# A change to a kernel

A Trainium2 kernel in Tile for eight cores. Each change is traced through the code before it is run; then its result is given, and at the end why.

## The inputs

From the reference program:

~~~python
kernel_name = 'mk_conv_seq_d1_conv_nchw512_d5b107'
_drawn_inputs = setup_float32
def setup_float32(seed: int = 0):
    np.random.seed(seed)
    _w = jnp.asarray
    def _rec_inputs():
        import jax
        import jax.numpy as jnp
        _gk = jax.random.key(0)
        x = 7.22e-05 + 1 * jax.random.normal(jax.random.fold_in(_gk, 1), (16, 512, 32, 32), jnp.float32)
        return x
    x = _rec_inputs()
    def _L0_conv_setup():
        import jax, jax.numpy as jnp
        import numpy as np
        NUM_HEADS = 8
        NUM_GROUPS = 32
        EPS = 1e-05
        def group_norm(x, scale, bias):
            b, c, t = x.shape
            xg = x.reshape(b, NUM_GROUPS, c // NUM_GROUPS, t)
            mean = xg.mean(axis=(2, 3), keepdims=True)
            var = xg.var(axis=(2, 3), keepdims=True)
            xn = ((xg - mean) * jax.lax.rsqrt(var + EPS)).reshape(b, c, t)
            return xn * scale[None, :, None] + bias[None, :, None]
        key = jax.random.key(0)
        ks = jax.random.split(key, 3)
        b, c, h, w = (16, 512, 32, 32)
        x = jax.random.normal(ks[0], (b, c, h, w), dtype=jnp.float32)
        gn_scale = jnp.ones((c,), jnp.float32)
        gn_bias = jnp.zeros((c,), jnp.float32)
        w_qkv = jax.random.normal(ks[1], (3 * c, c), jnp.float32) * c ** (-0.5)
        b_qkv = jnp.zeros((3 * c,), jnp.float32)
        w_proj = jax.random.normal(ks[2], (c, c), jnp.float32) * c ** (-0.5)
        b_proj = jnp.zeros((c,), jnp.float32)
        return {'x': x, 'gn_scale': gn_scale, 'gn_bias': gn_bias, 'w_qkv': w_qkv, 'b_qkv': b_qkv, 'w_proj': w_proj, 'b_proj': b_proj}
    _L0_conv_all = _L0_conv_setup()
    _L0_conv_in = {k: v for k, v in _L0_conv_all.items() if k in ('gn_scale', 'gn_bias', 'w_qkv', 'b_qkv', 'w_proj', 'b_proj', )}
    del _L0_conv_all
    return {
        "x": x,
        "L0_conv_gn_scale": _L0_conv_in["gn_scale"],
        "L0_conv_gn_bias": _L0_conv_in["gn_bias"],
        "L0_conv_w_qkv": _L0_conv_in["w_qkv"],
        "L0_conv_b_qkv": _L0_conv_in["b_qkv"],
        "L0_conv_w_proj": _L0_conv_in["w_proj"],
        "L0_conv_b_proj": _L0_conv_in["b_proj"],
    }
def setup_float32(seed=0):
    import zlib
    import numpy as np
    out = dict(_drawn_inputs(seed))
    spreads = {'L0_conv_gn_scale': (1.0, 0.545),
     'L0_conv_gn_bias': (0.0, 0.1),
     'L0_conv_b_qkv': (0.0, 0.1),
     'L0_conv_b_proj': (0.0, 0.1)}
    factors = {}
    for name, (base, spread) in spreads.items():
        noise = np.random.default_rng([zlib.crc32(name.encode()), seed]).standard_normal(out[name].shape)
        drawn = base * np.exp(spread * noise) if base else spread * noise
        out[name] = jnp.asarray(drawn.astype(out[name].dtype))
    for name, factor in factors.items():
        out[name] = (out[name] * factor).astype(out[name].dtype)
    return out
def setup_inputs():
    return {k: jnp.asarray(v).astype(jnp.bfloat16) for k, v in setup_float32(0).items()}
~~~

## The kernel

This version passes the check below.

~~~python
import contextlib
import numpy as np
import concourse.bass as bass
from concourse import mybir
from concourse.masks import make_identity
from concourse.replica_groups import get_cc_xor_peer_info
BF = mybir.dt.bfloat16
F32 = mybir.dt.float32
ALU = mybir.AluOpType
ACT = mybir.ActivationFunctionType
ENG = mybir.EngineType
PSUM = bass.MemoryType.PSUM
NCORE = 8
IMG = 2
C = 512
T = 1024
CT = 4
NT = 8
NP = 4
EPS = 1e-5
ARMS = 512
ROUNDS = [(0, 0, 512, False), (0, 512, 512, False), (1, 0, 512, False), (1, 512, 256, True), (1, 768, 256, True)]
LO, HI = slice(0, 64), slice(64, 128)
HALF = (LO, HI)
def input_shard_spec():
    return {"x": (("core_a", "core_b", "hbm"), None, None, None)}
def sync_dep():
    return mybir.DependencyInfo(mybir.DependencyClass.Sync, mybir.DependencyReason.DATA)
def kernel(tc, ins, outs):
    nc = tc.nc
    x = ins["x"].rearrange("b c h w -> b c (h w)")
    wqkv, wproj = ins["L0_conv_w_qkv"], ins["L0_conv_w_proj"]
    out = outs[0].rearrange("b c h w -> b c (h w)")
    grp = np.kron(np.eye(8, dtype=np.float32), np.full((16, 16), 1.0 / 16, np.float32))
    grp_d = nc.inline_tensor(grp, name="grp_c")
    recv = nc.dram_tensor("recv_buf", [NCORE, IMG, C, T], BF)
    with contextlib.ExitStack() as st:
        pool = lambda *a, **k: st.enter_context(tc.tile_pool(*a, **k))
        const = pool(name="const", bufs=1)
        raw = pool(name="raw", bufs=1)
        big = pool(name="big", bufs=1)
        work = pool(name="work", bufs=2)
        ppool = pool(name="pp", bufs=8)
        opool = pool(name="op", bufs=1)
        ps_s = pool(name="ps_s", bufs=2, space=PSUM)
        ps_1 = pool(name="ps_1", bufs=1, space=PSUM)
        recv_sb = {r: opool.tile([128, NCORE - 1, CT, n], BF, name=f"recv_sb{r}")
                   for r, (_, _, n, sb) in enumerate(ROUNDS) if sb}
        cc = st.enter_context(tc.collective(
            replica_groups=[list(range(NCORE))],
            shared_outs=[recv[:, :, :, :]] + [t[:] for t in recv_sb.values()], sems=len(ROUNDS)))
        st.enter_context(tc.manual_schedule(engines={ENG.PE, ENG.Activation, ENG.DVE}))
        def relay(before, after):
            nop = nc.gpsimd.nop()
            tc.add_manual_dep(nop.ins, before.ins.name, sync_dep(), reason="row tiles share a bank")
            tc.add_manual_dep(after.ins, nop.ins.name, sync_dep(), reason="row tiles share a bank")
        x_sb = [big.tile([128, CT, T], BF, name=f"x{i}") for i in range(IMG)]
        xn = [big.tile([128, CT, T], BF, name=f"xn{i}") for i in range(IMG)]
        wq_raw = raw.tile([128, NP, 3, C], BF, name="wq_raw")
        wp_raw = raw.tile([128, CT, C], BF, name="wp_raw")
        ident_f = raw.tile([128, 128], F32, name="ident_f")
        warm = raw.tile([128, 512], BF, name="warm")
        grp_sb = const.tile([128, 128], F32, name="grp")
        gam = const.tile([128, CT], BF, name="gam")
        bet = const.tile([128, CT], BF, name="bet")
        bqk = const.tile([128, 2, NP], BF, name="bqk")
        bv = const.tile([128, 8, 64], BF, name="bv")
        bp = const.tile([128, CT], BF, name="bp")
        xv = [x[i].rearrange("(ct p) t -> p ct t", p=128) for i in range(IMG)]
        wv = wqkv.rearrange("(j two t d) c -> j two d t c", j=NP, two=2, t=3)
        bq_v = ins["L0_conv_b_qkv"].rearrange("(j two t d) -> two d t j", j=NP, two=2, t=3)
        def load_w(j, eng):
            for two in range(2):
                eng.dma_start(out=wq_raw[HALF[two], j], in_=wv[j, two])
        nc.vector.memset(warm[:], 0.0)
        for ct in range(CT):
            nc.sync.dma_start(out=x_sb[0][:, ct, :], in_=xv[0][:, ct, :])
        load_w(0, nc.sync)
        nc.sync.dma_start(out=grp_sb[:], in_=grp_d[:, :])
        load_w(1, nc.sync)
        make_identity(nc, ident_f[:])
        nc.gpsimd.dma_start(out=gam[:], in_=ins["L0_conv_gn_scale"].rearrange("(ct p) -> p ct", p=128))
        nc.gpsimd.dma_start(out=bet[:], in_=ins["L0_conv_gn_bias"].rearrange("(ct p) -> p ct", p=128))
        for two in range(2):
            for t in (1, 0):
                nc.gpsimd.dma_start(out=bqk[HALF[two], t, :], in_=bq_v[two, :, t])
        nc.gpsimd.dma_start(out=bv[:], in_=ins["L0_conv_b_qkv"].rearrange("(o h t d) -> t o h d", o=1, t=3, d=64)[2].to_broadcast([128, 8, 64]))
        load_w(2, nc.sync)
        nc.sync.dma_start(out=x_sb[1][:], in_=xv[1])
        load_w(3, nc.sync)
        nc.sync.dma_start(out=wp_raw[:], in_=wproj.rearrange("(ot p) c -> p ot c", p=128))
        nc.gpsimd.dma_start(out=bp[:], in_=ins["L0_conv_b_proj"].rearrange("(ct p) -> p ct", p=128))
        ident = const.tile([128, 128], BF, name="ident")
        nc.vector.tensor_copy(ident[:], ident_f[:])
        mhalf = const.tile([128, CT], F32, name="mhalf")
        nc.gpsimd.memset(mhalf[:], -0.5)
        wT = big.tile([128, CT, NP, 3, 128], BF, name="wT")
        wpT = big.tile([128, CT, C], BF, name="wpT")
        class Norm:
            def __init__(self, i):
                self.i = i
                self.st = work.tile([128, CT, 2, 6], F32, tag="st", name="st")
                self.mv = work.tile([128, CT, 2], F32, tag="mv", name="mv")
            def stats(self, ct, halves=(0, 1)):
                for hf in halves:
                    nc.vector.bn_stats(self.st[:, ct, hf, :], x_sb[self.i][:, ct, hf * 512:hf * 512 + 512])
            def moments(self, cts):
                for ct in cts:
                    nc.vector.bn_aggr(self.mv[:, ct, :], self.st[:, ct])
                sq = work.tile([128, CT], F32, tag="sq0", name="sq0")
                sl = slice(cts[0], cts[-1] + 1, max(1, cts[-1] - cts[0]) if len(cts) == 2 else 1)
                nc.vector.tensor_tensor(sq[:, sl], self.mv[:, sl, 0], self.mv[:, sl, 0], ALU.mult)
                nc.vector.tensor_tensor(self.mv[:, sl, 1], self.mv[:, sl, 1], sq[:, sl], ALU.add)
            def group(self, psum_tile):
                nc.tensor.matmul(psum_tile, lhsT=grp_sb[:], rhs=self.mv[:].rearrange("p a b -> p (a b)"), start=True, stop=True)
                self.g = work.tile([128, CT, 2], F32, tag="g", name="g")
                nc.vector.tensor_copy(self.g[:].rearrange("p a b -> p (a b)"), psum_tile)
                sq = work.tile([128, CT], F32, tag="sq", name="sq")
                var = work.tile([128, CT], F32, tag="var", name="var")
                nc.vector.tensor_tensor(sq[:], self.g[:, :, 0], self.g[:, :, 0], ALU.mult)
                nc.vector.scalar_tensor_tensor(var[:], self.g[:, :, 1], EPS, sq[:], ALU.add, ALU.subtract)
                self.rstd = work.tile([128, CT], F32, tag="rstd", name="rstd")
                nc.gpsimd.tensor_tensor(self.rstd[:], var[:], mhalf[:], ALU.pow)
            def affine(self):
                self.a = work.tile([128, CT], F32, tag="ga", name="ga")
                nc.vector.tensor_tensor(self.a[:], self.rstd[:], gam[:], ALU.mult)
                self.b = work.tile([128, CT], F32, tag="gb", name="gb")
                nc.vector.tensor_tensor(self.b[:], self.g[:, :, 0], self.a[:], ALU.mult)
                nc.vector.tensor_tensor(self.b[:], bet[:], self.b[:], ALU.subtract)
            def apply(self, ct, act=False):
                i = self.i
                if act:
                    nc.scalar.activation(xn[i][:, ct, :], x_sb[i][:, ct, :], ACT.Identity, bias=self.b[:, ct:ct + 1], scale=self.a[:, ct:ct + 1])
                else:
                    nc.vector.tensor_scalar(xn[i][:, ct, :], x_sb[i][:, ct, :], self.a[:, ct:ct + 1], self.b[:, ct:ct + 1], ALU.mult, ALU.add)
        q = [big.tile([128, NP, T], BF, name=f"q{i}") for i in range(IMG)]
        k = [big.tile([128, NP, T], BF, name=f"k{i}") for i in range(IMG)]
        vT = [big.tile([128, NT, 8, 66], BF, name=f"v{i}") for i in range(IMG)]
        attn = [big.tile([128, NT, 8, 64], BF, name=f"attn{i}") for i in range(IMG)]
        rden = const.tile([128, IMG, NT, 8], F32, name="rden")
        def one_bank(tag, shape, dt=F32, name="bank"):
            return ps_1.tile(shape, dt, tag=tag, name=name)
        def m_pair(shape, dt=F32, tag="m"):
            return [ps_1.tile(shape, dt, tag=f"{tag}{u}", name=f"{tag}{u}_ps") for u in range(2)]
        def warm_up(n):
            ps = one_bank("av1", [128, 512], name="warm_ps")
            for _ in range(n):
                nc.tensor.matmul(ps[:], lhsT=warm[:, 0:128], rhs=warm[:], start=True, stop=True)
        def w_tr_wide(j):
            ps = ps_s.tile([128, 3, CT, 128], BF, tag="s", name="ps_w")
            for t in (1, 0, 2):
                for ct in range(CT):
                    nc.tensor.transpose(ps[:, t, ct, :], wq_raw[:, j, t, ct * 128:ct * 128 + 128], ident[:])
            for t in (1, 0, 2):
                nc.scalar.copy(wT[:, :, j, t, :], ps[:, t])
        def evac_qk(i, typ, j, u, ps, act=False):
            dst = (q, k)[typ][i][:, j, u * 512:u * 512 + 512]
            if act:
                nc.scalar.activation(dst, ps[:], ACT.Identity, bias=bqk[:, typ, j:j + 1])
            else:
                nc.vector.tensor_scalar(dst, ps[:], bqk[:, typ, j:j + 1], None, ALU.add)
        def evac_v(i, j, u, ps):
            nc.vector.tensor_tensor(vT[i][:, 4 * u:4 * u + 4, 2 * j:2 * j + 2, 0:64],
                                    ps[:].rearrange("p s (h d) -> p s h d", d=64),
                                    bv[:, 2 * j:2 * j + 2, :].unsqueeze(1).to_broadcast([128, 4, 2, 64]), ALU.add)
        def qk_full(typ, u, tag, act):
            ps = one_bank(tag, [128, 512])
            for ct in range(CT):
                nc.tensor.matmul(ps[:], lhsT=wT[:, ct, 0, typ, :], rhs=xn[0][:, ct, u * 512:u * 512 + 512], start=ct == 0, stop=ct == CT - 1)
            evac_qk(0, typ, 0, u, ps, act)
        def v_full(u):
            ps = one_bank(f"m{u}", [128, 4, 128])
            for s in range(4):
                for ct in range(CT):
                    nc.tensor.matmul(ps[:, s, :], lhsT=xn[0][:, ct, (4 * u + s) * 128:(4 * u + s) * 128 + 128], rhs=wT[:, ct, 0, 2, :],
                                     start=(s == 0 and ct == 0), stop=(s == 3 and ct == CT - 1), skip_group_check=True)
            evac_v(0, 0, u, ps)
        class Swap:
            def __init__(self, shape, steps, evac, pre=None, tag="m"):
                self.shape, self.steps, self.evac, self.pre, self.tag = shape, steps, evac, pre, tag
                self.ps = None
            def phase(self, ph, part=0, parts=1):
                if ph == 0 and part == 0:
                    self.ps = m_pair(self.shape, tag=self.tag)
                    self.lists = [list(self.steps(u, self.ps[u])) for u in range(2)]
                n = len(self.lists[0])
                mm = None
                for idx in range(n * part // parts, n * (part + 1) // parts):
                    for hf in range(2):
                        u = hf ^ ph
                        o, lhsT, rhs = self.lists[u][idx]
                        mm = nc.tensor.matmul(o, lhsT=lhsT[HALF[hf]], rhs=rhs[HALF[hf]], start=(ph == 0 and idx == 0),
                                              stop=(ph == 1 and idx == n - 1), skip_group_check=True)
                        if ph == 1 and idx == 0 and hf == 0:
                            relay(self.last, mm)
                self.last = mm
                if ph == 1 and part == parts - 1:
                    for u in range(2):
                        self.evac(u, self.ps[u])
        def qk_task(i, typ, j):
            def steps(u, ps):
                for ct in range(CT):
                    yield ps[:], wT[:, ct, j, typ, :], xn[i][:, ct, u * 512:u * 512 + 512]
            return Swap([128, 512], steps, lambda u, ps: evac_qk(i, typ, j, u, ps))
        def v_task(i, j):
            def steps(u, ps):
                for s in range(4):
                    for ct in range(CT):
                        yield ps[:, s, :], xn[i][:, ct, (4 * u + s) * 128:(4 * u + s) * 128 + 128], wT[:, ct, j, 2, :]
            return Swap([128, 4, 128], steps, lambda u, ps: evac_v(i, j, u, ps))
        def tr_task(srcs, dst):
            def run():
                n = len(srcs)
                ps = m_pair([128, n, CT, 64], BF, tag="av")
                for a, src in enumerate(srcs):
                    for ct in range(CT):
                        for u in range(2):
                            nc.tensor.transpose(ps[u][:, a, ct, :], src[HALF[u], ct * 128:ct * 128 + 128], ident[HALF[u], HALF[u]])
                for u in range(2):
                    nc.vector.tensor_copy(dst(u), ps[u][:])
            return run
        def w_task(j):
            return tr_task([wq_raw[:, j, t] for t in range(3)], lambda u: wT[:, :, j, :, HALF[u]].rearrange("p ct t o -> p t ct o"))
        wp_task = tr_task([wp_raw[:, t] for t in range(CT)], lambda u: wpT[:].rearrange("p ct (t o) -> p t ct o", o=128)[:, :, :, HALF[u]])
        stage = {}
        attnT = {}
        pending = []
        def attn_tr(i, a):
            t = work.tile([128, CT, 2, 128], BF, tag="attnT", name="attnT")
            attnT[(i, a)] = t
            srcs = [attn[i][:, 2 * a + b].rearrange("p h d -> p (h d)") for b in range(2)]
            return tr_task(srcs, lambda u: t[:, :, :, HALF[u]].rearrange("p ct b t -> p b ct t"))
        def find_round(i, a):
            r = next(r for r, (ri, c0, n, _) in enumerate(ROUNDS) if ri == i and c0 <= a * 256 < c0 + n)
            if r not in stage:
                stage[r] = opool.tile([128, CT, ROUNDS[r][2]], BF, name=f"stage{r}")
            return r, a * 256 - ROUNDS[r][1]
        def proj_task(i, a):
            def steps(u, ps):
                for o in range(2):
                    for ct in range(CT):
                        yield ps[:, o, :], wpT[:, ct, (2 * u + o) * 128:(2 * u + o) * 128 + 128], attnT[(i, a)][:, ct].rearrange("p b t -> p (b t)")
            def evac(u, ps):
                r, off = find_round(i, a)
                for o in range(2):
                    ot = 2 * u + o
                    nc.vector.scalar_tensor_tensor(stage[r][:, ot, off:off + 256], ps[:, o, :], bp[:, ot:ot + 1],
                                                   x_sb[i][:, ot, a * 256:a * 256 + 256], ALU.add, ALU.add)
                if u == 1 and off + 256 == ROUNDS[r][2]:
                    pending.append(r)
            return Swap([128, 2, 256], steps, evac)
        def send(r):
            i, c0, n, sb = ROUNDS[r]
            nc.sync.dma_start(out=out[i].rearrange("(ot p) t -> p ot t", p=128)[:, :, c0:c0 + n], in_=stage[r][:])
            for arm in tc.SwitchCoreId([ENG.Pool, ENG.SP], n=ARMS):
                me = arm.logical % NCORE
                if me:
                    peer = get_cc_xor_peer_info(arm.logical, me, node_id_4=arm.node_id_4)
                    dst = recv_sb[r][:, me - 1] if sb else recv[me, i].rearrange("(ot p) t -> p ot t", p=128)[:, :, c0:c0 + n]
                    cc.remote_dma(dst, stage[r][:], remote_sem=cc.sems[r], pid=peer.peer_pid,
                                  routing_id=peer.peer_routing_id, dma_engine_mask=peer.peer_dma_mask)
                    continue
                inc = sum(bin(get_cc_xor_peer_info(arm.logical + s, s, node_id_4=arm.node_id_4).peer_dma_mask).count("1")
                          for s in range(1, NCORE))
                if r == 0:
                    cc.wait_entry_barrier(synchronizes=[recv[:, :, :, :]])
                if sb:
                    cc.wait_inc(cc.sems[r], inc, acquire=[recv_sb[r][:]])
                    for s in range(1, NCORE):
                        nc.sync.dma_start(out=out[IMG * s + i].rearrange("(ot p) t -> p ot t", p=128)[:, :, c0:c0 + n],
                                          in_=recv_sb[r][:, s - 1])
                else:
                    src = recv[1:NCORE, i, :, c0:c0 + n]
                    cc.wait_inc(cc.sems[r], inc, acquire=[src])
                    nc.sync.dma_start(out=out.rearrange("(r i) c t -> r i c t", i=IMG)[1:NCORE, i, :, c0:c0 + n], in_=src)
        order = [(0, j, a) for j in range(NP) for a in range(4)]
        order += [(1, j, a) for j in range(NP) for a in range(2)]
        order += [(1, j, a) for a in range(2, 4) for j in range(NP)]
        NG = len(order)
        N = 4 * NG
        P = {}
        AV = {}
        nxt = [0]
        def half(m):
            i, j, a = order[m // 4]
            return i, j, 2 * a + (m % 4) // 2, m % 2
        def s_next():
            m = nxt[0]
            nxt[0] += 1
            if m >= N:
                return
            i, j, tt, h = half(m)
            ps = ps_s.tile([128, 2, 4, 128], F32, tag="s", name="s_ps")
            for s in range(4):
                for u in range(2):
                    nc.tensor.matmul(ps[:, u, s, :], lhsT=k[i][HALF[u], j, (4 * h + s) * 128:(4 * h + s) * 128 + 128],
                                     rhs=q[i][HALF[u], j, tt * 128:tt * 128 + 128], start=s == 0, stop=s == 3, skip_group_check=True)
            P[m] = ppool.tile([128, 2, 4, 128], BF, tag="p", name="p")
            nc.scalar.activation(P[m][:], ps[:], ACT.Exp, scale=0.125)
        def av_run(g, seq):
            for hs, typ in seq:
                m = 4 * g + hs
                i, j, tt, h = half(m)
                mm = None
                for s in range(4):
                    for hf in range(2):
                        u = hf ^ typ
                        mm = nc.tensor.matmul(AV["ps"][u][:, hs // 2, :], lhsT=P[m][HALF[hf], u, s, :],
                                              rhs=vT[i][HALF[hf], 4 * h + s, 2 * j + u, 0:65],
                                              start=(hs == 0 and typ == 0 and s == 0), stop=(hs == 3 and typ == 0 and s == 3),
                                              skip_group_check=True)
                        if s == 0 and hf == 0 and typ != AV["typ"]:
                            relay(AV["mm"], mm)
                            AV["typ"] = typ
                AV["mm"] = mm
        def normalise(g):
            i, j, a = order[g]
            rd = [rden[:, i, 2 * a:2 * a + 2, 2 * j + u] for u in range(2)]
            for u in range(2):
                nc.vector.reciprocal(rd[u], AV["ps"][u][:, :, 64])
            for u in range(2):
                nc.vector.tensor_tensor(attn[i][:, 2 * a:2 * a + 2, 2 * j + u, :], AV["ps"][u][:, :, 0:64],
                                        rd[u].unsqueeze(2).to_broadcast([128, 2, 64]), ALU.mult)
        n0, n1 = Norm(0), Norm(1)
        junk = work.tile([128, T], BF, tag="junk", name="junk")
        n0.stats(0)
        n0.stats(2)
        nc.scalar.activation(junk[:], x_sb[0][:, 1, :], ACT.Square, scale=1.0 / 32, accum_out=n0.mv[:, 1, 1:2])
        nc.scalar.activation(junk[:], x_sb[0][:, 1, :], ACT.Identity, scale=1.0 / 1024, accum_out=n0.mv[:, 1, 0:1])
        n0.stats(3)
        n0.moments((0,))
        n0.moments((2, 3))
        warm_up(20)
        w_tr_wide(0)
        n0.group(one_bank("m0", [128, 2 * CT])[:])
        n0.affine()
        w_tr_wide(1)
        warm_up(6)
        for ct in range(CT):
            n0.apply(ct, act=ct == 3)
        for i in range(IMG):
            nc.gpsimd.memset(vT[i][:, :, :, 64:65], 1.0)
        qk_full(1, 0, "m0", False)
        qk_full(0, 0, "m1", True)
        qk_full(1, 1, "av0", False)
        s_next()
        qk_full(0, 1, "av1", False)
        s_next()
        v_full(0)
        v_full(1)
        s_next()
        qkv = lambda i, j: [qk_task(i, 1, j), qk_task(i, 0, j), v_task(i, j)]
        slots = []
        for i in range(IMG):
            for j in range(NP):
                if (i, j) != (0, 0):
                    slots += qkv(i, j)
        between = {}
        after_a = {}
        between[0] = w_task(2)
        between[1] = w_task(3)
        between[2] = wp_task
        for ct in range(CT):
            after_a[1 + ct] = lambda ct=ct: n1.stats(ct)
        def g1():
            n1.moments((0, 1, 2, 3))
            n1.group(one_bank("av0", [128, 2 * CT])[:])
        def g2():
            n1.affine()
            n1.apply(0)
            n1.apply(1)
        def g3():
            n1.apply(2)
            n1.apply(3)
        between[5] = g1
        after_a[6] = g2
        after_a[7] = g3
        done = {(0, a): 16 for a in range(4)}
        done.update({(1, 0): 24, (1, 1): 24, (1, 2): 28})
        for (i, a), g in done.items():
            g = max(g, len(slots))
            while len(slots) < g:
                slots.append(None)
            between[g - 1] = attn_tr(i, a)
            slots.append(proj_task(i, a))
        final = proj_task(1, 3)
        task = None
        for g in range(NG):
            if task:
                task.phase(1, 0, 2)
            s_next()
            if task:
                task.phase(1, 1, 2)
            if g in after_a:
                after_a[g]()
            AV["ps"] = m_pair([128, 2, 65], tag="av")
            AV["typ"] = 0
            av_run(g, [(0, 0), (1, 0)])
            s_next()
            av_run(g, [(0, 1), (1, 1), (2, 1), (3, 1)])
            s_next()
            av_run(g, [(2, 0), (3, 0)])
            normalise(g)
            task = slots[g] if g < len(slots) else None
            if task:
                task.phase(0)
            s_next()
            if g in between:
                between[g]()
            while pending:
                send(pending.pop(0))
        attn_tr(1, 3)()
        final.phase(0)
        final.phase(1)
        while pending:
            send(pending.pop(0))
~~~

## The check

Each version is built for the chip and then run in the instruction-level simulator with its race detector on. The run must end, and the outputs must be finite and agree with the reference within bounds. A version can fail by a data race, a semaphore race, a deadlock, NaN or inf, wrong values, a read of memory that it has not written, or a refusal by the build. The simulator fills memory that was never written with NaN and refuses most reads of bytes that still belong to an earlier tile. Tile gives a tile its slot at its first write; tiles of one tag take their slots in the order in which the code first writes them, while other ready work may be reordered; a deadlock over slots is found when the kernel is built.

## Change 1, to the kernel above

~~~diff
--- before.py
+++ after.py
@@ -20,6 +20,7 @@
 EPS = 1e-5
 ARMS = 512
 ROUNDS = [(0, 0, 512, False), (0, 512, 512, False), (1, 0, 512, False), (1, 512, 256, True), (1, 768, 256, True)]
+AHEAD = 12
 LO, HI = slice(0, 64), slice(64, 128)
 HALF = (LO, HI)
 def input_shard_spec():
@@ -40,7 +41,7 @@
         raw = pool(name="raw", bufs=1)
         big = pool(name="big", bufs=1)
         work = pool(name="work", bufs=2)
-        ppool = pool(name="pp", bufs=8)
+        ppool = pool(name="pp", bufs=AHEAD + 2)
         opool = pool(name="op", bufs=1)
         ps_s = pool(name="ps_s", bufs=2, space=PSUM)
         ps_1 = pool(name="ps_1", bufs=1, space=PSUM)
@@ -49,13 +50,13 @@
         cc = st.enter_context(tc.collective(
             replica_groups=[list(range(NCORE))],
             shared_outs=[recv[:, :, :, :]] + [t[:] for t in recv_sb.values()], sems=len(ROUNDS)))
-        st.enter_context(tc.manual_schedule(engines={ENG.PE, ENG.Activation, ENG.DVE}))
+        st.enter_context(tc.manual_schedule(engines={ENG.PE, ENG.Activation, ENG.DVE, ENG.Pool, ENG.SP}))
         def relay(before, after):
             nop = nc.gpsimd.nop()
             tc.add_manual_dep(nop.ins, before.ins.name, sync_dep(), reason="row tiles share a bank")
             tc.add_manual_dep(after.ins, nop.ins.name, sync_dep(), reason="row tiles share a bank")
         x_sb = [big.tile([128, CT, T], BF, name=f"x{i}") for i in range(IMG)]
-        xn = [big.tile([128, CT, T], BF, name=f"xn{i}") for i in range(IMG)]
+        xn = [big.tile([128, CT, T], BF, tag=("late" if i == 0 else "xn1"), name=f"xn{i}") for i in range(IMG)]
         wq_raw = raw.tile([128, NP, 3, C], BF, name="wq_raw")
         wp_raw = raw.tile([128, CT, C], BF, name="wp_raw")
         ident_f = raw.tile([128, 128], F32, name="ident_f")
@@ -127,16 +128,16 @@
                 self.b = work.tile([128, CT], F32, tag="gb", name="gb")
                 nc.vector.tensor_tensor(self.b[:], self.g[:, :, 0], self.a[:], ALU.mult)
                 nc.vector.tensor_tensor(self.b[:], bet[:], self.b[:], ALU.subtract)
-            def apply(self, ct, act=False):
+            def apply(self, ct, act=False, c=slice(0, T)):
                 i = self.i
                 if act:
-                    nc.scalar.activation(xn[i][:, ct, :], x_sb[i][:, ct, :], ACT.Identity, bias=self.b[:, ct:ct + 1], scale=self.a[:, ct:ct + 1])
+                    nc.scalar.activation(xn[i][:, ct, c], x_sb[i][:, ct, c], ACT.Identity, bias=self.b[:, ct:ct + 1], scale=self.a[:, ct:ct + 1])
                 else:
-                    nc.vector.tensor_scalar(xn[i][:, ct, :], x_sb[i][:, ct, :], self.a[:, ct:ct + 1], self.b[:, ct:ct + 1], ALU.mult, ALU.add)
+                    nc.vector.tensor_scalar(xn[i][:, ct, c], x_sb[i][:, ct, c], self.a[:, ct:ct + 1], self.b[:, ct:ct + 1], ALU.mult, ALU.add)
         q = [big.tile([128, NP, T], BF, name=f"q{i}") for i in range(IMG)]
         k = [big.tile([128, NP, T], BF, name=f"k{i}") for i in range(IMG)]
         vT = [big.tile([128, NT, 8, 66], BF, name=f"v{i}") for i in range(IMG)]
-        attn = [big.tile([128, NT, 8, 64], BF, name=f"attn{i}") for i in range(IMG)]
+        attn = [big.tile([128, NT, 8, 64], BF, name="attn0"), None]
         rden = const.tile([128, IMG, NT, 8], F32, name="rden")
         def one_bank(tag, shape, dt=F32, name="bank"):
             return ps_1.tile(shape, dt, tag=tag, name=name)
@@ -208,16 +209,19 @@
                     for ct in range(CT):
                         yield ps[:, s, :], xn[i][:, ct, (4 * u + s) * 128:(4 * u + s) * 128 + 128], wT[:, ct, j, 2, :]
             return Swap([128, 4, 128], steps, lambda u, ps: evac_v(i, j, u, ps))
-        def tr_task(srcs, dst):
+        def tr_task(srcs, dst, cts=range(CT), act=()):
             def run():
                 n = len(srcs)
-                ps = m_pair([128, n, CT, 64], BF, tag="av")
+                ps = m_pair([128, n, len(cts), 64], BF, tag="av")
                 for a, src in enumerate(srcs):
-                    for ct in range(CT):
+                    for c, ct in enumerate(cts):
                         for u in range(2):
-                            nc.tensor.transpose(ps[u][:, a, ct, :], src[HALF[u], ct * 128:ct * 128 + 128], ident[HALF[u], HALF[u]])
+                            nc.tensor.transpose(ps[u][:, a, c, :], src[HALF[u], ct * 128:ct * 128 + 128], ident[HALF[u], HALF[u]])
                 for u in range(2):
-                    nc.vector.tensor_copy(dst(u), ps[u][:])
+                    if u in act:
+                        nc.scalar.copy(dst(u), ps[u][:])
+                    else:
+                        nc.vector.tensor_copy(dst(u), ps[u][:])
             return run
         def w_task(j):
             return tr_task([wq_raw[:, j, t] for t in range(3)], lambda u: wT[:, :, j, :, HALF[u]].rearrange("p ct t o -> p t ct o"))
@@ -225,15 +229,19 @@
         stage = {}
         attnT = {}
         pending = []
-        def attn_tr(i, a):
-            t = work.tile([128, CT, 2, 128], BF, tag="attnT", name="attnT")
-            attnT[(i, a)] = t
-            srcs = [attn[i][:, 2 * a + b].rearrange("p h d -> p (h d)") for b in range(2)]
-            return tr_task(srcs, lambda u: t[:, :, :, HALF[u]].rearrange("p ct b t -> p b ct t"))
+        def attn_tr(i, a, cts=range(CT), act=()):
+            def run():
+                if (i, a) not in attnT:
+                    attnT[(i, a)] = work.tile([128, CT, 2, 128], BF, tag="attnT", name="attnT")
+                t = attnT[(i, a)]
+                srcs = [attn[i][:, 2 * a + b].rearrange("p h d -> p (h d)") for b in range(2)]
+                tr_task(srcs, lambda u: t[:, cts[0]:cts[-1] + 1, :, HALF[u]].rearrange("p ct b t -> p b ct t"), cts, act)()
+            return run
         def find_round(i, a):
             r = next(r for r, (ri, c0, n, _) in enumerate(ROUNDS) if ri == i and c0 <= a * 256 < c0 + n)
             if r not in stage:
-                stage[r] = opool.tile([128, CT, ROUNDS[r][2]], BF, name=f"stage{r}")
+                flat = opool.tile([128, CT * 512], BF, tag="stage", bufs=2, name="stage")
+                stage[r] = flat[:, 0:CT * ROUNDS[r][2]].rearrange("p (ct t) -> p ct t", ct=CT)
             return r, a * 256 - ROUNDS[r][1]
         def proj_task(i, a):
             def steps(u, ps):
@@ -251,13 +259,13 @@
             return Swap([128, 2, 256], steps, evac)
         def send(r):
             i, c0, n, sb = ROUNDS[r]
-            nc.sync.dma_start(out=out[i].rearrange("(ot p) t -> p ot t", p=128)[:, :, c0:c0 + n], in_=stage[r][:])
+            nc.sync.dma_start(out=out[i].rearrange("(ot p) t -> p ot t", p=128)[:, :, c0:c0 + n], in_=stage[r])
             for arm in tc.SwitchCoreId([ENG.Pool, ENG.SP], n=ARMS):
                 me = arm.logical % NCORE
                 if me:
                     peer = get_cc_xor_peer_info(arm.logical, me, node_id_4=arm.node_id_4)
                     dst = recv_sb[r][:, me - 1] if sb else recv[me, i].rearrange("(ot p) t -> p ot t", p=128)[:, :, c0:c0 + n]
-                    cc.remote_dma(dst, stage[r][:], remote_sem=cc.sems[r], pid=peer.peer_pid,
+                    cc.remote_dma(dst, stage[r], remote_sem=cc.sems[r], pid=peer.peer_pid,
                                   routing_id=peer.peer_routing_id, dma_engine_mask=peer.peer_dma_mask)
                     continue
                 inc = sum(bin(get_cc_xor_peer_info(arm.logical + s, s, node_id_4=arm.node_id_4).peer_dma_mask).count("1")
@@ -274,22 +282,35 @@
                     cc.wait_inc(cc.sems[r], inc, acquire=[src])
                     nc.sync.dma_start(out=out.rearrange("(r i) c t -> r i c t", i=IMG)[1:NCORE, i, :, c0:c0 + n], in_=src)
         order = [(0, j, a) for j in range(NP) for a in range(4)]
-        order += [(1, j, a) for j in range(NP) for a in range(2)]
-        order += [(1, j, a) for a in range(2, 4) for j in range(NP)]
+        order += [(1, j, a) for j in range(2) for a in range(3)]
+        order += [(1, j, a) for j in range(2, NP) for a in range(2)]
+        order += [(1, j, 2) for j in range(2, NP)] + [(1, j, 3) for j in range(NP)]
         NG = len(order)
         N = 4 * NG
         P = {}
         AV = {}
         nxt = [0]
+        done = [0]
         def half(m):
             i, j, a = order[m // 4]
             return i, j, 2 * a + (m % 4) // 2, m % 2
-        def s_next():
+        clock = [0.0]
+        exp_end = {-2: 0.0, -1: 0.0}
+        have = {(0, 0): 0.0}
+        def pe(ns):
+            clock[0] += ns
+        def s_next(extra=False):
             m = nxt[0]
-            nxt[0] += 1
-            if m >= N:
+            if m >= N or m - done[0] > AHEAD:
                 return
             i, j, tt, h = half(m)
+            if have[(i, j)] > clock[0] and m - done[0] > 4:
+                return
+            if extra and exp_end[m - 2] + 60 > clock[0]:
+                return
+            nxt[0] += 1
+            clock[0] = max(clock[0], exp_end[m - 2] + 60) + 264
+            exp_end[m] = max(exp_end[m - 1], clock[0] + 180) + 960
             ps = ps_s.tile([128, 2, 4, 128], F32, tag="s", name="s_ps")
             for s in range(4):
                 for u in range(2):
@@ -313,6 +334,7 @@
                             relay(AV["mm"], mm)
                             AV["typ"] = typ
                 AV["mm"] = mm
+                pe(132)
         def normalise(g):
             i, j, a = order[g]
             rd = [rden[:, i, 2 * a:2 * a + 2, 2 * j + u] for u in range(2)]
@@ -324,11 +346,11 @@
         n0, n1 = Norm(0), Norm(1)
         junk = work.tile([128, T], BF, tag="junk", name="junk")
         n0.stats(0)
+        n0.moments((0,))
         n0.stats(2)
         nc.scalar.activation(junk[:], x_sb[0][:, 1, :], ACT.Square, scale=1.0 / 32, accum_out=n0.mv[:, 1, 1:2])
         nc.scalar.activation(junk[:], x_sb[0][:, 1, :], ACT.Identity, scale=1.0 / 1024, accum_out=n0.mv[:, 1, 0:1])
         n0.stats(3)
-        n0.moments((0,))
         n0.moments((2, 3))
         warm_up(20)
         w_tr_wide(0)
@@ -336,8 +358,9 @@
         n0.affine()
         w_tr_wide(1)
         warm_up(6)
-        for ct in range(CT):
-            n0.apply(ct, act=ct == 3)
+        for hf in range(2):
+            for ct in range(CT):
+                n0.apply(ct, act=ct == 3, c=slice(hf * 512, hf * 512 + 512))
         for i in range(IMG):
             nc.gpsimd.memset(vT[i][:, :, :, 64:65], 1.0)
         qk_full(1, 0, "m0", False)
@@ -349,19 +372,21 @@
         v_full(0)
         v_full(1)
         s_next()
-        qkv = lambda i, j: [qk_task(i, 1, j), qk_task(i, 0, j), v_task(i, j)]
+        W = {(i, j): [qk_task(i, 1, j), qk_task(i, 0, j), v_task(i, j)] for i in range(IMG) for j in range(NP)}
         slots = []
-        for i in range(IMG):
-            for j in range(NP):
-                if (i, j) != (0, 0):
-                    slots += qkv(i, j)
-        between = {}
-        after_a = {}
-        between[0] = w_task(2)
-        between[1] = w_task(3)
-        between[2] = wp_task
-        for ct in range(CT):
-            after_a[1 + ct] = lambda ct=ct: n1.stats(ct)
+        for ij in [(0, 1), (0, 2), (0, 3), (1, 0), (1, 1)]:
+            slots += [(t, ij if n == 1 else None) for n, t in enumerate(W[ij])]
+        PJ = lambda i, a: (proj_task(i, a), None)
+        (k2, q2, v2), (k3, q3, v3) = W[(1, 2)], W[(1, 3)]
+        slots += [(k2, None), PJ(0, 0), PJ(0, 1), (q2, (1, 2)), (v2, None), (k3, None), (q3, (1, 3)), (v3, None),
+                  PJ(0, 2), PJ(0, 3), None, PJ(1, 0), PJ(1, 1), PJ(1, 2)]
+        slots += [None] * (NG - len(slots))
+        have = {ij: 1e12 for ij in W}
+        have[(0, 0)] = 0.0
+        between = {0: w_task(2), 1: w_task(3), 2: wp_task}
+        after_a = {1 + ct: (lambda ct=ct: n1.stats(ct)) for ct in range(CT)}
+        for g, t in [(15, (0, 0)), (16, (0, 1)), (22, (0, 2)), (23, (0, 3)), (25, (1, 0)), (26, (1, 1)), (27, (1, 2))]:
+            between[g] = attn_tr(*t)
         def g1():
             n1.moments((0, 1, 2, 3))
             n1.group(one_bank("av0", [128, 2 * CT])[:])
@@ -375,42 +400,91 @@
         between[5] = g1
         after_a[6] = g2
         after_a[7] = g3
-        done = {(0, a): 16 for a in range(4)}
-        done.update({(1, 0): 24, (1, 1): 24, (1, 2): 28})
-        for (i, a), g in done.items():
-            g = max(g, len(slots))
-            while len(slots) < g:
-                slots.append(None)
-            between[g - 1] = attn_tr(i, a)
-            slots.append(proj_task(i, a))
-        final = proj_task(1, 3)
+        F = {"typ": 0}
+        def f_steps(u, srcs):
+            for o in range(2):
+                ot = 2 * u + o
+                for c in srcs:
+                    if c == "x":
+                        yield F["ps"][u][:, o, :], ident, x_sb[1][:, ot, 768:1024]
+                    else:
+                        yield F["ps"][u][:, o, :], wpT[:, c, ot * 128:ot * 128 + 128], attnT[(1, 3)][:, c].rearrange("p b t -> p (b t)")
+        def f_phase(typ, srcs, first=False):
+            if first:
+                F["ps"] = m_pair([128, 2, 256])
+            lists = [list(f_steps(u, srcs)) for u in range(2)]
+            mm = None
+            for idx in range(len(lists[0])):
+                for hf in range(2):
+                    u = hf ^ typ
+                    o, lhsT, rhs = lists[u][idx]
+                    mm = nc.tensor.matmul(o, lhsT=lhsT[HALF[hf]], rhs=rhs[HALF[hf]], start=first and idx == 0, stop=False, skip_group_check=True)
+                    if idx == 0 and hf == 0 and typ != F["typ"]:
+                        relay(F["last"], mm)
+                        F["typ"] = typ
+            F["last"] = mm
+            pe(132 * len(lists[0]))
+        filler = {(NG - 2, 0): lambda: f_phase(0, ("x", 0, 1), first=True), (NG - 2, 1): lambda: f_phase(1, ("x", 0, 1)),
+                  (NG - 1, 0): lambda: f_phase(1, (2,)), (NG - 1, 1): lambda: f_phase(0, (2,))}
+        between[NG - 3] = attn_tr(1, 3, range(2))
+        between[NG - 2] = attn_tr(1, 3, range(2, 3))
         task = None
+        clock[0] = exp_end[2] - 1500
         for g in range(NG):
+            if order[g][0] == 1 and attn[1] is None:
+                attn[1] = big.tile([128, NT, 8, 64], BF, tag="late", name="attn1")
+            done[0] = 4 * g
             if task:
-                task.phase(1, 0, 2)
+                task[0].phase(1, 0, 2)
+                pe(530)
             s_next()
             if task:
-                task.phase(1, 1, 2)
+                task[0].phase(1, 1, 2)
+                pe(530)
+                if task[1]:
+                    have[task[1]] = clock[0] + 1500
             if g in after_a:
                 after_a[g]()
             AV["ps"] = m_pair([128, 2, 65], tag="av")
             AV["typ"] = 0
             av_run(g, [(0, 0), (1, 0)])
             s_next()
-            av_run(g, [(0, 1), (1, 1), (2, 1), (3, 1)])
+            if (g, 0) in filler:
+                filler[(g, 0)]()
+            av_run(g, [(0, 1), (1, 1)])
+            s_next(extra=True)
+            av_run(g, [(2, 1), (3, 1)])
             s_next()
+            if (g, 1) in filler:
+                filler[(g, 1)]()
             av_run(g, [(2, 0), (3, 0)])
             normalise(g)
-            task = slots[g] if g < len(slots) else None
+            task = slots[g]
+            while pending:
+                send(pending.pop(0))
             if task:
-                task.phase(0)
+                task[0].phase(0)
+                pe(1060)
+            else:
+                s_next(extra=True)
             s_next()
             if g in between:
                 between[g]()
-            while pending:
-                send(pending.pop(0))
-        attn_tr(1, 3)()
-        final.phase(0)
-        final.phase(1)
-        while pending:
-            send(pending.pop(0))
+                pe(280)
+            if not task:
+                s_next(extra=True)
+        attn_tr(1, 3, range(3, 4), act=(1,))()
+        r, off = find_round(1, 3)
+        t = attnT[(1, 3)][:, 3].rearrange("p b t -> p (b t)")
+        for u in range(2):
+            for o in range(2):
+                ot = 2 * u + o
+                nc.tensor.matmul(F["ps"][u][:, o, :], lhsT=wpT[:, 3, ot * 128:ot * 128 + 128], rhs=t, start=False, stop=o == 1, skip_group_check=True)
+            for o in range(2):
+                ot = 2 * u + o
+                dst = stage[r][:, ot, off:off + 256]
+                if u:
+                    nc.scalar.activation(dst, F["ps"][u][:, o, :], ACT.Identity, bias=bp[:, ot:ot + 1])
+                else:
+                    nc.vector.tensor_scalar(dst, F["ps"][u][:, o, :], bp[:, ot:ot + 1], None, ALU.add)
+        send(r)
~~~

### Trace

1. The diff, in order.
- `AHEAD = 12`; `ppool` goes from 8 to 14 buffers.
- Pool and SP join the manually ordered engines.
- `xn0` takes tag `late`, shared with a lazily made `attn1`.
- `apply` gains a column slice; `tr_task` and `attn_tr` gain `cts` and `act`, and the `attnT` tile is made inside `run`.
- Stages become a two-buffer tag `stage` of flat tiles, read as views.
- `order` is permuted; `s_next` may now return without issuing, by a Python clock.
- `n0.moments((0,))` moves up, and `apply` of image 0 runs in halves.
- New slot list, `between`, `F` filler matmuls in `m0`/`m1`, earlier `send`, and a new tail.

2. Space: `p` tiles add 6 x 2 KiB. Sharing `late` saves 8 KiB (both tiles are 4096 bf16 per partition). Stages fall from 4+4+4+2+2 = 16 KiB to 8 KiB. The net is 4 KiB less. PSUM keeps 2 x 2 banks for `s` plus m0, m1, av0, av1, which is eight.

3. Can `P[m]` be missing in `av_run`? Three scores precede the loop. In a trip with nxt = 4g+3, the first plain call issues 4g+3 and the second 4g+4 (difference 4, never held). Calls three and four can be held only by `have[(i, j)] > clock[0] and m - done[0] > 4`. So the dates of `have` decide.
- (0,1) is group 4; its q is slot 1, dated at g=2. By call three of g=3 the clock has passed 1056 of AV, 1060 of phase 0, 280 and another 1060, above the 1500.
- (0,2): slot 4, dated g=5, needed from call three of g=7. (0,3): slot 7, g=8, needed at g=11. (1,0): slot 10, g=11, needed at 15. (1,1): slot 13, g=14, needed at 18.
- (1,2): slot 18, g=19, group 22. (1,3): slot 21, g=22, group 24, with call three of g=23 behind the same 1500-plus of clock.
No plain call is held at the point where it matters, so nxt never falls below 4g+3 at a trip's start.

4. Can a score read q or k before they are written? An early score needs a finite `have`, set after q's phase 1, and k's slot comes before q's in each list (k2 at 15, q2 at 18; k3 at 20, q3 at 21). V is in time as well: v2 ends at g=20 for group 22, v3 at g=23 for group 24, (0,1) at g=3 for group 4.

5. `p` slots: the highest m is 4g+12, whose slot last held 4g-2. Its AV reads lie in the previous group, earlier in PE order, so the exp waits only backwards.

6. NG is 16+6+4+2+4 = 32. Slots: 15 for five triples, then k2 15, PJ00 16, PJ01 17, q2 18, v2 19, k3 20, q3 21, v3 22, PJ02 23, PJ03 24, None 25, PJ10 26, PJ11 27, PJ12 28, and three Nones. Phase 0 runs before `between[g]`, so each transpose must sit at an earlier g: 15, 16, 22, 23, 25, 26, 27 serve 16, 17, 23, 24, 26, 27, 28. Are the heads complete? (1,0) ends with (1,3,0) at 24, (1,1) with (1,3,1) at 25, (1,2) with (1,3,2) at 27, each normalised before its transpose.

7. `attnT` has two slots. (1,2) takes (1,0)'s at g=27, after PJ10's phase 1 at the start of 27. (1,3) takes (1,1)'s at g=29, after PJ11 ended at 28. The tile is now written first in the order of `run`, so the rotation agrees with the code.

8. Stage slots: round 0 first written at g=17 and sent at 18; round 1 at 24 and 25; round 2 takes round 0's slot at 27; round 3 takes round 1's at 29; round 4 takes round 2's at the tail, after its send at 28. Every release stands earlier in program order. Rounds 3 and 4 use `flat[:, 0:1024]`, and only those bytes are read.

9. `late`: the last reader of `xn0` is the (0,3) v task, slot 8, ending at g=9. `attn1` is first written by `normalise(16)`. The transposes for (1,3) read columns `ct*128` for ct 0 and 1 at g=29 (groups 28 and 29 done), ct 2 at g=30, ct 3 after g=31; heads 2j and 2j+1 are exactly ct j.

10. Does in-order Pool with relays hang? A nop waits for an earlier matmul, and the later matmul waits for the nop; nothing older on Pool waits for that later matmul. On core 0 `wait_inc` can stand before relay nops and stall PE, but logical^me = 0, so every other core only sends to core 0 and waits for none of its data. Core 0's stall ends when the peers reach the same round. SP holds loads first, then sends, whose inputs precede them. No cycle appears.

11. `F` row tiles. At g=30: typ 0 writes LO into m0 and HI into m1, then typ 1 swaps, with `relay(F["last"], mm)`. At g=31: typ 1 continues unrelayed with the same mapping, then typ 0 is relayed. The relay covers earlier matmuls because the Trainium skill's TensorE page (Matmul & The Clock Gate) says matmuls complete in program order. The 128-row tail matmuls need ct 3 of `attnT`, whose copies wait for later PE transposes, so all half-row writes have finished. The split `av_run` keeps `AV["typ"]` at 1 and adds no unguarded switch.

12. Accumulation bits: only idx 0 (o=0, "x") starts, once per bank; the PSUM page says this clears the whole bank in the written quadrants, so o=1 overwrites first, then adds. M is 128, covering all quadrants. The sum holds both ident halves of x, ct 0, 1, 2 by halves, and ct 3 whole; `bp` comes at evacuation. `PJ12` is evacuated at g=29, before `F["ps"]` at g=30.

13. Tail engines: ACT reads bank m1 and DVE bank m0, writing disjoint `ot` rows of the stage; both may read PSUM. The copies of av0 and av1 are likewise on separate banks.

14. Start: moments of ct 0 need only `stats(0)`. The half-width applies fill columns 0-511 of all four ct, then 512-1023, and `qk_full` follows both.

15. Forecast: nothing found fails. The riskiest new access is the half-row `F` accumulation in m0/m1 across groups, closed by the relay at each typ switch and by the final wait on `attnT`. A smaller doubt is builder treatment of Pool and SP in manual order around `SwitchCoreId`, where the printed lines show no cycle. A pass is expected.

Verdict before the run: it passes the check (chance of passing: 82 in 100).

### Result

The version passed the check.

## Why change 1 passed

A near version read memory that it had not written, or went out of bounds:

~~~text
concourse.bass_interp.WorkerFailure: Worker process crashed during simulation: 6 (exit code 1)
Worker 6 raised RuntimeError: Attempt to read data for sbuf tensor q1_174 (id: 27) accessed memory that's uninitialized
~~~

From that version to this one:

~~~diff
--- before.py
+++ after.py
@@ -297,5 +297,5 @@
         clock = [0.0]
         exp_end = {-2: 0.0, -1: 0.0}
-        have = {}
+        have = {(0, 0): 0.0}
         def pe(ns):
             clock[0] += ns
@@ -305,5 +305,7 @@
                 return
             i, j, tt, h = half(m)
-            if extra and (exp_end[m - 2] + 60 > clock[0] or have[(i, j)] > clock[0]):
+            if have[(i, j)] > clock[0] and m - done[0] > 4:
+                return
+            if extra and exp_end[m - 2] + 60 > clock[0]:
                 return
             nxt[0] += 1
~~~

The riskiest place is a score issued several groups early, before its q or k columns are evacuated. The code decides it through `if have[(i, j)] > clock[0] and m - done[0] > 4: return`. Every `have` entry except (0, 0) stays at 1e12 until its q task's second phase, evacuation included, has been emitted. So scores more than four ahead are held until then. The exempt score, at most 4g+4, belongs at the latest to group g+1, whose q was emitted at least one trip earlier (q3 at g=22 for group 24, exempt at g=23).

The near version tested `have` only under `extra`, so its plain calls were limited by `AHEAD` alone. Score 88, the first of (1,2), is 12 ahead at g=19, and only that trip's first call precedes q2's evacuation; `AHEAD` stops g=18 at score 84, so that call issues 85 at most and 88 comes after q2. Score 96, the first of (1,3), is 12 ahead at g=21, while q3 is evacuated at g=22. By the same limit g=21 starts at score 93 at most, so 96 comes after that trip's first call, when k3 has been evacuated and q3 has not, which fits a message about `q1_174`. The message does not name the pair, but (1,3) is the only pair of image 1 whose first score `AHEAD` lets out before its q: (1,0) and (1,1) have theirs evacuated at g=11 and g=14, and scores 64 and 76 are within 12 only from g=13 and g=16.

The entry `(0, 0): 0.0` is needed because plain calls before the loop now look up `have`.

On a chip. No chip run of this version is shown, and a pass in the simulator leaves that open.

The trace in hindsight. Steps 3 and 4 decided it: the `have` dates and the evacuation of q before any early score.

Step 4 is false in "an early score needs a finite `have`": with m - done[0] equal to 4 a score issues whatever `have` holds. It is harmless, since the dates in step 3 show q emitted by then.

Step 10 is false in "`wait_inc` can stand before relay nops and stall PE": as called here it only declares a count and holds no engine. Later accesses to the acquired buffers wait, here core 0's output DMA on SP. The no-cycle finding survives.

The pass settles in the simulator the doubt about Pool and SP in manual order around `SwitchCoreId`, and the half-row accumulation.

To carry over. When a software clock lets scores run ahead of the tasks that write their q and k, check that every issuing call, the plain ones too, comes after the writer has been emitted, by a gate or by the slot order, and try the largest lead at each pair's first group.
